# A change to a kernel

A Trainium2 kernel in raw Bass for eight cores. Each change is traced through the code before it is run; then its result is given, and at the end why.

## The inputs

From the reference program:

~~~python
kernel_name = 'mk_recurrent_d2_jaxref_r8_1193d6'
~~~

The reference program's inputs, by name, type and shape, before any split over the cores:

~~~text
L0_attn_x: float32 [2, 1024, 128]
L0_attn_wq: float32 [128, 128]
L0_attn_wk: float32 [128, 128]
L0_attn_wv: float32 [128, 128]
L0_attn_wo: float32 [128, 128]
L0_ffn_w_gate: float32 [352, 128]
L0_ffn_w_up: float32 [352, 128]
L0_ffn_w_down: float32 [128, 352]
L1_attn_w_qkvb: float32 [3088, 128]
L1_attn_w_o: float32 [128, 1024]
L1_attn_ln_g: float32 [128]
L1_attn_ln_b: float32 [128]
L1_ffn_Wr: float32 [128, 4]
L1_ffn_br: float32 [4]
L1_ffn_W1: float32 [4, 128, 512]
L1_ffn_b1: float32 [4, 512]
L1_ffn_W2: float32 [4, 512, 128]
L1_ffn_b2: float32 [4, 128]
~~~

## The kernel

This version passes the check below. Parts that the changes do not touch are left out, as marked.

~~~python
import concourse.bass as bass
from concourse import mybir
from contextlib import ExitStack
CORES = 8
P = 128
SEQS, SEQ, D = 2, 1024, 128
BLOCKS = SEQ // P
HALF = SEQ // 2
HB = BLOCKS // 2
CHUNKS = 4
CHUNK_TILES = [[(i, t) for i in (2 * n, 2 * n + 1) for t in range(SEQS)] for n in range(CHUNKS)]
DVE_TILES = (2, 0, 0, 0)
HEADS, DH = 16, 64
HD = HEADS * DH
FF0 = 352
BLK = 16
EXPERTS, FF1, TOPK = 4, 512, 2
FT = FF1 // P
NF = EXPERTS * FT
SMALL = HEADS + EXPERTS
NB = 3 * HD + SMALL
EPS = 1e-5
SCALE0 = float(D) ** -0.5
SCALE1 = float(DH) ** -0.5
def recurrent_d2_kernel(nc, x, w_attn0, w_gate_up, w_down, rope, w_qkvb, w_o, rows, w1, b1, w2, b2, out):
    fp32 = mybir.dt.float32
    ALU = mybir.AluOpType
    ACT = mybir.ActivationFunctionType
    X_AX = mybir.AxisListType.X
    STEP = 2.0 ** 22 - 4.0
    ctx = ExitStack()
    with ctx:
        def sb(name, shape, dt=fp32):
            return ctx.enter_context(nc.sbuf_tensor(name, shape, dt))
        def pb(name, shape):
            return ctx.enter_context(nc.psum_tensor(name, shape, fp32))
        def sem(name):
            return ctx.enter_context(nc.semaphore(name))
        X = sb("X", [P, BLOCKS, SEQS, D])
        XN_ROPE = sb("XN_ROPE", [P, 4 * SEQ])
        XNT = sb("XNT", [P, SEQS, BLOCKS, P])
        KCS = sb("KCS", [P, 2, SEQS, SEQ])
        PRT = sb("PRT", [P, 2, SEQS, SEQ])
        XN = XN_ROPE[:, 0:2 * SEQ].rearrange("p (i t d) -> p i t d", i=BLOCKS, t=SEQS)
        ROPE = XN_ROPE[:, 2 * SEQ:4 * SEQ].rearrange("p (m s) -> p m s", m=2)
        KC, KS = KCS[:, 0, :, :], KCS[:, 1, :, :]
        PR, PT = PRT[:, 0, :, :], PRT[:, 1, :, :]
        WA = sb("WA", [P, 6, D])
        WVO = sb("WVO", [P, D])
        WGU_ALL = sb("WGU", [P, 2 * 3 * D])
        WGU = WGU_ALL[:, :].rearrange("p (n c k) -> p n c k", n=2, c=3)
        WD = sb("WD", [P, FF0])
        WGUT = sb("WGUT", [P, 2, FF0])
        WDT = sb("WDT", [P, 3, D])
        WB = sb("WB", [P, NB])
        W1 = sb("W1", [P, EXPERTS * FF1])
        WO = sb("WO", [P, HD // P, D])
        ROWS = sb("ROWS", [P, 2 * D + EXPERTS])
        B1 = sb("B1", [P, NF])
# ... lines 60 to 71 left out
        QP = sb("QP", [P, 2, 2, SEQS, P])
        QR = sb("QR", [P, 2, SEQS, P])
        xq = sb("xq", [P, SEQS * D])
        xqT = sb("xqT", [P, SEQS, P])
        def quant_buffers(name, width):
            return [sb(f"{name}_{part}", [P, n]) for part, n in
                    (("amax", width // BLK), ("scale", width // BLK), ("twice", width // BLK), ("inv", width // BLK), ("size", width))]
# ... lines 79 to 87 left out
        AT = sb("AT", [P, SEQS, P])
# ... lines 89 to 96 left out
        ve1 = sb("ve1", [P, SEQS])
        rstd1 = sb("rstd1", [P, SEQS])
        x1n = sb("x1n", [P, SEQS, D])
        x1T = sb("x1T", [P, SEQS, P])
        tb = sb("tb", [P, SEQS, HEADS])
        sig = sb("sig", [P, SEQS, HEADS])
        nlg = sb("nlg", [P, SEQS, EXPERTS])
# ... lines 104 to 111 left out
        EX = XN_ROPE[:, :].rearrange("p (n c) -> p n c", n=4)
        F = KCS[:, :, :, :].rearrange("p m t s -> p (m t) s")
        PD = PRT[:, :, :, :].rearrange("p m t s -> p (m t) s")
# ... lines 115 to 118 left out
        nd = sb("nd", [P, 4, HEADS])
        zz = sb("zz", [P, 3, HEADS])
        rz = sb("rz", [P, 3, HEADS])
        cc = sb("cc", [P, 10, HEADS])
        OX = sb("OX", [P, HD])
        OV = WB[:, 0:2 * HD].rearrange("p (t c) -> p t c", t=SEQS)
        OT = XNT
        hT = sb("hT", [P, 8, SEQS * P])
        mo = sb("mo", [P, 2, SEQS, D])
# ... lines 128 to 136 left out
        R0 = pb("R0", [P, 1024])
        R1 = pb("R1", [P, 1024])
        HH = pb("HH", [P, 1024])
        YY = pb("YY", [P, 1024])
        XT_SLOTS = (R0[:, 0:512], R0[:, 512:1024], R1[:, 0:512], R1[:, 512:1024])
        K_SLOTS = (HH[:, 512:1024], YY[:, 0:512], R0[:, 0:512], R0[:, 512:1024])
        S_SLOTS = (R1, HH)
        HQ_SLOTS = (YY[:, 512:1024], R0[:, 512:1024])
        GU_SLOTS = (YY, R0)
        QK_SLOTS = (R1, R0, HH, R1)
        V_SLOTS = (YY, R0)
        DOWN = (YY[:, 0:D], HH[:, 512:512 + D])
        X1T_SLOTS = (R0[:, 0:P], HH[:, 2 * P:3 * P])
        SM = R0[:, 768:768 + SEQS * SMALL].rearrange("p (t c) -> p t c", t=SEQS)
        H = [HH[:, 0:256], HH[:, 512:768], R1[:, 0:256], R1[:, 512:768]] + [HH[:, f % 2 * 512:f % 2 * 512 + 256] for f in range(4, NF)]
        Y = [R1[:, k * 256:(k + 1) * 256] for k in range(EXPERTS)]
        OT_SLOTS = (HH, YY)
        WO_SLOTS = (R0[:, 0:D], R0[:, 512:512 + D])
        x_in = [sem(f"x_in{n}") for n in range(CHUNKS)]
        wgu_in, wd_in, wa_in = sem("wgu_in"), sem("wd_in"), sem("wa_in")
        rope_in = [sem(f"rope_in{h}") for h in range(2)]
        wb_in, w1_in, b1_in, w2_in = sem("wb_in"), sem("w1_in"), sem("b1_in"), sem("w2_in")
        wo_in, b2_in, rows_in = sem("wo_in"), sem("b2_in"), sem("rows_in")
        ident_zeroed, const_ready = sem("ident_zeroed"), sem("const_ready")
        dve_step = sem("dve_step")
# ... lines 162 to 176 left out
        gu_done, gate_tanh, h_read, hq_ready = sem("gu_done"), sem("gate_tanh"), sem("h_read"), sem("hq_ready")
        hqT_done, hqT_copied, down_done, down_tanh = sem("hqT_done"), sem("hqT_copied"), sem("down_done"), sem("down_tanh")
        x1_ready, var1_ready, rstd1_ready, x1n_ready = sem("x1_ready"), sem("var1_ready"), sem("rstd1_ready"), sem("x1n_ready")
        x1T_done, x1T_ready = sem("x1T_done"), sem("x1T_ready")
        small_done, beta_tanh, logits_read = sem("small_done"), sem("beta_tanh"), sem("logits_read")
        logits_ready, lexp_ready, gates_ready = sem("logits_ready"), sem("lexp_ready"), sem("gates_ready")
        qk_done, qk_relu, qk_exp, feat_ready = sem("qk_done"), sem("qk_relu"), sem("qk_exp"), sem("feat_ready")
        prod_ready = sem("prod_ready")
        v_done = sem("v_done")
        o0_ready, v1_read, o1_ready = sem("o0_ready"), sem("v1_read"), sem("o1_ready")
        oT_done, oT_copied, wo_done = sem("oT_done"), sem("oT_copied"), sem("wo_done")
        mlp1_done, hT_ready, mlp2_done = sem("mlp1_done"), sem("hT_ready"), sem("mlp2_done")
        gwT_done, gwT_copied, bias_done, bias_copied = sem("gwT_done"), sem("gwT_copied"), sem("bias_done"), sem("bias_copied")
# ... lines 190 to 192 left out
        block = ctx.enter_context(nc.Block())
        def by_head(ap):
            return ap.rearrange("p (h d) -> p h d", d=DH)
        def by_seq(ap):
            return ap.rearrange("p (t k) -> p t k", t=SEQS)
        def flat(ap):
            return ap.rearrange("p t d -> p (t d)")
        @block.sync
        def _(sp):
            for n in (0, 2):
                sp.dma_start(X[:, 2 * n:2 * n + 2, :, :], x[:, 2 * n:2 * n + 2, :, :]).then_inc(x_in[n], 16)
            sp.dma_start(WGU_ALL[:, :].rearrange("p (n c k) -> p n c k", n=2, c=3), w_gate_up).then_inc(wgu_in, 16)
            sp.dma_start(ROPE[:, :, 0:HALF], rope[:, :, 0:HALF]).then_inc(rope_in[0], 16)
            sp.dma_start(WD[:, :], w_down).then_inc(wd_in, 16)
            sp.dma_start(WB[:, :], w_qkvb).then_inc(wb_in, 16)
            sp.dma_start(W1[:, :].rearrange("p (e f) -> p e f", e=EXPERTS), w1.rearrange("e d f -> d e f")).then_inc(w1_in, 16)
            sp.dma_start(ROWS[:, :], rows).then_inc(rows_in, 16)
            sp.dma_start(B1[:, :], b1).then_inc(b1_in, 16)
            sp.dma_start(B2[:, :], b2).then_inc(b2_in, 16)
            sp.dma_start(W2[:, :, :], w2.rearrange("e (c p) d -> p (e c) d", p=P)).then_inc(w2_in, 16)
            sp.dma_start(WO[:, :, :], w_o).then_inc(wo_in, 16)
            for t in range(SEQS):
                sp.wait_ge(out_ready, t + 1)
                sp.dma_start(out[:, t, :], OUT[:, t, :]).then_inc(out_sent, 16)
            sp.wait_ge(out_sent, 16 * SEQS)
        @block.gpsimd
        def _(pool):
# ... lines 220 to 229 left out
            def chunk_rstd(n):
                cols = slice(4 * n, 4 * n + 4)
                pool.wait_ge(var_ready, n + 1)
                gp.tensor_tensor(rstd[:, cols], ve[:, cols], minus_half[:, :], ALU.pow).then_inc(rstd_ready, 1)
            for n in range(CHUNKS):
                chunk_rstd(n)
            pool.wait_ge(q_prod, 1)
            gp.tensor_tensor(QR[:, 0, :, :], QP[:, 0, 0, :, :], QP[:, 0, 1, :, :], ALU.add).then_inc(qr_ready, 1)
            pool.wait_ge(q_prod, 3)
            gp.tensor_tensor(QR[:, 1, :, :], QP[:, 1, 0, :, :], QP[:, 1, 1, :, :], ALU.subtract).then_inc(qr_ready, 1)
            for t in range(SEQS):
                pool.wait_ge(var1_ready, t + 1)
                gp.tensor_tensor(rstd1[:, t:t + 1], ve1[:, t:t + 1], minus_half[:, 0:1], ALU.pow).then_inc(rstd1_ready, 1)
            def product(n, f0, f1):
                pool.wait_ge(feat_ready, max(f0, f1) + 1)
                gp.tensor_tensor(PD[:, n, :], F[:, f0, :], F[:, f1, :], ALU.mult).then_inc(prod_ready, 1)
            product(0, 0, 1)
            product(1, 1, 2)
            product(3, 1, 3)
            product(2, 2, 3)
            def rstd_out(t):
                pool.wait_ge(var2_ready, t + 1)
                gp.tensor_tensor(rstd2[:, t:t + 1], ve2[:, t:t + 1], minus_half[:, 0:1], ALU.pow).then_inc(rstd2_ready, 1)
            for t in range(SEQS):
                rstd_out(t)
        @block.scalar
        def _(act):
# ... lines 257 to 263 left out
            def normalise(n):
                act.wait_ge(nmr_ready, n + 1)
                for i, t in CHUNK_TILES[n][DVE_TILES[n]:]:
                    col = 2 * i + t
                    sc.activation(XN[:, i, t, :], X[:, i, t, :], ACT.Identity, bias=nmr[:, col:col + 1],
                                  scale=rstd[:, col:col + 1]).then_inc(xn_act, 1)
            def copy_xnT(n):
                act.wait_ge(xnT_done, n + 1)
                sc.activation(XNT[:, :, 2 * n:2 * n + 2, :], XT_SLOTS[n].rearrange("p (t i k) -> p t i k", t=SEQS, i=2),
                              ACT.Copy).then_inc(xnT_ready, 1)
            def size(q, src, b0, width):
                return sc.activation(q[4][:, b0:b0 + width], src, ACT.Abs, scale=STEP)
            def size_weights():
                act.wait_ge(w_scaled, 1)
                size(q_w, WGU_ALL[:, :], 0, 2 * 3 * D).then_inc(w_sized, 1)
            def size_w_down():
                act.wait_ge(d_scaled, 1)
                size(q_d, WD[:, :], 0, FF0).then_inc(d_sized, 1)
            def size_hidden(t):
                act.wait_ge(h_scaled, t + 1)
                size(q_h, sg[:, t, :], t * FF0, FF0).then_inc(h_sized, 1)
# ... lines 285 to 294 left out
            act.wait_ge(wvo_done, 1)
            sc.activation(WVO[:, :], YY[:, 896:1024], ACT.Copy).then_inc(wvo_ready, 1)
            size_weights()
            act.wait_ge(xqT_done, 1)
            sc.activation(xqT[:, :, :].rearrange("p t k -> p (t k)"), YY[:, 512:768], ACT.Copy).then_inc(xqT_copied, 1)
            def copy_wguT(k, n):
                act.wait_ge(wguT_done, k + 1)
                sc.activation(WGUT[:, n, :], YY[:, n * 512:n * 512 + FF0], ACT.Copy).then_inc(wguT_copied, 1)
            size_w_down()
            copy_wguT(0, 0)
            copy_wguT(1, 1)
            def gate(t):
                act.wait_ge(gu_done, t + 1)
                sc.activation(tg[:, t, :], GU_SLOTS[t][:, 0:FF0], ACT.Tanh, scale=0.5).then_inc(gate_tanh, 1)
            def exp_scores(t, h):
                act.wait_ge(nmax_ready, t + 1)
                sc.activation(PR[:, t, h * HALF:h * HALF + HALF], S_SLOTS[t][:, h * 512:h * 512 + 512], ACT.Exp,
                              bias=nmax[:, t:t + 1], scale=SCALE0, accum_out=rsum[:, t, h:h + 1]).then_inc(p_ready, 1)
            def copy_pT(t):
                act.wait_ge(pT_done, 2 * t + 1)
                sc.activation(PT[:, t, 0:HALF], S_SLOTS[t][:, 0:512], ACT.Copy).then_inc(pT_copied, 1)
            def copy_at(t):
                act.wait_ge(at_done, t + 1)
                sc.activation(AT[:, t, :], S_SLOTS[t][:, 0:P], ACT.Copy).then_inc(at_copied, 1)
            def copy_pT1(t):
                act.wait_ge(pT_done, 2 * t + 2)
                sc.activation(PT[:, t, HALF:SEQ], S_SLOTS[t][:, 512:1024], ACT.Copy).then_inc(pT_copied, 1)
            def copy_hidden(t):
                act.wait_ge(hqT_done, t + 1)
                sc.activation(hqT[:, 0:2, t, :], HQ_SLOTS[t][:, 0:2 * P].rearrange("p (c k) -> p c k", c=2), ACT.Copy).then_inc(hqT_copied, 1)
                sc.activation(hqT[0:96, 2, t, :], HQ_SLOTS[t][0:96, 2 * P:3 * P], ACT.Copy).then_inc(hqT_copied, 1)
            def tanh_down(t):
                act.wait_ge(down_done, t + 1)
                sc.activation(td[:, t, :], DOWN[t], ACT.Tanh, scale=0.5).then_inc(down_tanh, 1)
            def copy_x1T(t):
                act.wait_ge(x1T_done, t + 1)
                sc.activation(x1T[:, t, :], X1T_SLOTS[t], ACT.Copy).then_inc(x1T_ready, 1)
            gate(0)
            exp_scores(0, 0)
            exp_scores(0, 1)
            size_hidden(0)
            gate(1)
            copy_pT(0)
            copy_pT1(0)
            act.wait_ge(wdT_done, 1)
            sc.activation(WDT[:, 0:2, :].rearrange("p c d -> p (c d)"), YY[:, D:3 * D], ACT.Copy).then_inc(wdT_copied, 1)
            sc.activation(WDT[0:96, 2, :], YY[0:96, 3 * D:4 * D], ACT.Copy).then_inc(wdT_copied, 1)
            exp_scores(1, 0)
            exp_scores(1, 1)
# ... lines 344 to 353 left out
            def relu(n):
                act.wait_ge(qk_done, n + 1)
                sc.activation(EX[:, n, :], QK_SLOTS[n][:, :], ACT.Relu, scale=-1.0).then_inc(qk_relu, 1)
            def exp(n):
                act.wait_ge(qk_relu, n + 1)
                sc.activation(EX[:, n, :], EX[:, n, :], ACT.Exp, scale=-1.0).then_inc(qk_exp, 1)
# ... lines 360 to 374 left out
            def copy_oT(t, half):
                act.wait_ge(oT_done, 2 * t + half + 1)
                sc.activation(OT[:, t, 4 * half:4 * half + 4, :].rearrange("p c k -> p (c k)"),
                              OT_SLOTS[t][:, half * 512:half * 512 + 512], ACT.Copy).then_inc(oT_copied, 1)
            for f in range(NF):
                act.wait_ge(mlp1_done, f + 1)
                if f >= 8:
                    act.wait_ge(mlp2_done, f // FT - 1)
                sc.activation(hT[:, f % 8, :], H[f], ACT.Gelu, bias=B1[:, f:f + 1]).then_inc(hT_ready, 1)
            act.wait_ge(gwT_done, 1)
            sc.activation(gwT[:, :, :], by_seq(HH[0:EXPERTS, 0:256]), ACT.Copy).then_inc(gwT_copied, 1)
            act.wait_ge(bias_done, 1)
            sc.activation(mo[:, 1, :, :], by_seq(HH[:, 512:768]), ACT.Copy).then_inc(bias_copied, 1)
            for t in range(SEQS):
                for half in range(2):
                    copy_oT(t, half)
            act.wait_ge(moe_summed, 1)
            sc.activation(tm[:, :, :], mo[:, 1, :, :], ACT.Tanh).then_inc(moe_tanh, 1)
        @block.vector
        def _(dve):
            v = nc.vector
            steps = [0]
            def mark(ins):
                steps[0] += 1
                ins.then_inc(dve_step, 1)
                return steps[0]
            def need(step):
                dve.wait_ge(dve_step, step)
            def link(ins):
                need(mark(ins))
            def blocks(ap):
                return ap.rearrange("p (n k) -> p n k", k=BLK)
            def one_statistic(col):
                return v.bn_stats(st[:, col, :], X[:, col // 2, col % 2, :])
            def statistics(n):
                dve.wait_ge(x_in[n], 16)
                for col in range(4 * n, 4 * n + 4):
                    last = one_statistic(col)
                return mark(last)
            def moments(n, step):
                need(step)
                for col in range(4 * n, 4 * n + 4):
                    last = v.bn_aggr(mv[:, col, :], st[:, col, :])
                link(last)
                v.tensor_scalar(ve[:, 4 * n:4 * n + 4], mv[:, 4 * n:4 * n + 4, 1], EPS, None, ALU.add).then_inc(var_ready, 1)
            def normalise(n):
                dve.wait_ge(rstd_ready, n + 1)
                cols = slice(4 * n, 4 * n + 4)
                v.scalar_tensor_tensor(nmr[:, cols], mv[:, cols, 0], -1.0, rstd[:, cols], ALU.mult, ALU.mult).then_inc(nmr_ready, 1)
                for i, t in CHUNK_TILES[n][:DVE_TILES[n]]:
                    col = 2 * i + t
                    v.tensor_scalar(XN[:, i, t, :], X[:, i, t, :], mv[:, col, 0:1], rstd[:, col:col + 1],
                                    ALU.subtract, ALU.mult).then_inc(xn_dve, 1)
            def block_max(q, src, b):
                return v.tensor_reduce(q[0][:, b], blocks(src), axis=X_AX, op=ALU.max, apply_absolute_value=True)
            def block_scale(q, b):
                return v.tensor_scalar(q[1][:, b], q[0][:, b], 1.0 / 6.0, 1e-12, ALU.mult, ALU.max)
            def block_inverse(q, b):
                return v.reciprocal(q[3][:, b], q[1][:, b])
            def times(q, part, dst, src, b):
                n = b.stop - b.start
                return v.tensor_tensor(blocks(dst), blocks(src), q[part][:, b].unsqueeze(2).broadcast_to([P, n, BLK]), ALU.mult)
            def rounded(q, a, e):
                return v.scalar_tensor_tensor(a, q[4][:, e], 1.5 * STEP, a, ALU.max, ALU.subtract)
# ... lines 439 to 468 left out
            Q = HH[:, 0:512].rearrange("p (m t k) -> p m t k", m=2, t=SEQS)
# ... lines 470 to 477 left out
            def chunk(n):
                return slice(2 * n * P, 2 * n * P + 2 * P)
            def roped(n, table, dst):
                dve.wait_ge(k_done, n + 1)
                dve.wait_ge(rope_in[n // 2], 16)
                return v.tensor_tensor(dst[:, :, chunk(n)], by_seq(K_SLOTS[n]),
                                       ROPE[:, table, chunk(n)].unsqueeze(1).broadcast_to([P, SEQS, 2 * P]), ALU.mult)
            def cosine(n):
                roped(n, 0, KC).then_inc(kc_ready, 1)
            def sine(n):
                roped(n, 1, KS).then_inc(ks_ready, 1)
# ... lines 489 to 526 left out
            def half_max(t, h):
                dve.wait_ge(scores_done, ((1, 3), (2, 4))[t][h])
                return mark(v.tensor_reduce(smax[:, t, h:h + 1], S_SLOTS[t][:, h * 512:h * 512 + 512], axis=X_AX, op=ALU.max))
            def row_max(t, step):
                need(step)
                v.tensor_scalar(nmax[:, t:t + 1], smax[:, t, 0:1], smax[:, t, 1:2], -SCALE0, ALU.max, ALU.mult).then_inc(nmax_ready, 1)
# ... lines 533 to 535 left out
            def silu(t):
                dve.wait_ge(gate_tanh, t + 1)
                return mark(v.scalar_tensor_tensor(sg[:, t, :], tg[:, t, :], 1.0, GU_SLOTS[t][:, 0:FF0], ALU.add, ALU.mult))
            def times_up(t):
                v.tensor_tensor(sg[:, t, :], sg[:, t, :], GU_SLOTS[t][:, 512:512 + FF0], ALU.mult).then_inc(h_read, 1)
            nb = FF0 // BLK
            b, e = [slice(t * nb, t * nb + nb) for t in range(SEQS)], [slice(t * FF0, t * FF0 + FF0) for t in range(SEQS)]
            def half_scales(t):
                ins = v.tensor_scalar(q_h[2][:, b[t]], q_h[0][:, b[t]], 1.0 / 6.0, 2e-12, ALU.mult, ALU.max)
                step = mark(ins)
                v.tensor_scalar(q_h[1][:, b[t]], q_h[0][:, b[t]], 0.5 / 6.0, 1e-12, ALU.mult, ALU.max)
                return step
            def half_inverse(t):
                return v.reciprocal(q_h[3][:, b[t]], q_h[2][:, b[t]])
# ... lines 550 to 584 left out
            def ffn_gated(t):
                dve.wait_ge(down_tanh, t + 1)
                return mark(v.scalar_tensor_tensor(g0[:, t, :], td[:, t, :], 1.0, DOWN[t], ALU.add, ALU.mult))
            def attention_gated(t):
                dve.wait_ge(s_done, t + 1)
                return mark(v.scalar_tensor_tensor(g0[:, t, :], S_SLOTS[t][:, P:2 * P], rinv[:, t:t + 1], g0[:, t, :], ALU.mult, ALU.mult))
            def residual(t):
                v.scalar_tensor_tensor(x1[:, t, :], g0[:, t, :], 0.5, X[:, 0, t, :], ALU.mult, ALU.add).then_inc(x1_ready, 1)
            def variance(t):
                dve.wait_ge(x1_ready, t + 1)
                link(v.bn_stats(st1[:, t, :], x1[:, t, :]))
                link(v.bn_aggr(mv1[:, t, :], st1[:, t, :]))
                v.tensor_scalar(ve1[:, t:t + 1], mv1[:, t, 1:2], EPS, None, ALU.add).then_inc(var1_ready, 1)
            def normalise1(t):
                dve.wait_ge(rstd1_ready, t + 1)
                v.tensor_scalar(x1n[:, t, :], x1[:, t, :], mv1[:, t, 0:1], rstd1[:, t:t + 1], ALU.subtract,
                                ALU.mult).then_inc(x1n_ready, 1)
            k0 = ffn_gated(0)
            need(k0)
            need(kr)
            need(attention_gated(0))
# ... lines 606 to 613 left out
            kr = mark(v.reciprocal(rinv[:, 1:2], rall[:, 1:2]))
            need(k1)
            times(q_h, 1, sg[:, 1, :], sg[:, 1, :], b[1]).then_inc(hq_ready, 1)
            need(ffn_gated(1))
            need(kr)
            need(attention_gated(1))
            residual(1)
            variance(1)
            normalise1(1)
            def features(n):
                dve.wait_ge(qk_exp, n + 1)
                v.scalar_tensor_tensor(F[:, n, :], QK_SLOTS[n][:, :], 0.0, EX[:, n, :], ALU.max, ALU.add).then_inc(feat_ready, 1)
            def sum_features(n):
                dve.wait_ge(feat_ready, n + 1)
                return mark(v.tensor_reduce(fs[:, n, :], by_head(F[:, n, :]), axis=X_AX, op=ALU.add))
            def dot(n, k):
                dve.wait_ge(prod_ready, k)
                return mark(v.tensor_reduce(dots[:, n, :], by_head(PD[:, n, :]), axis=X_AX, op=ALU.add))
            def weigh(dst, values, coef):
                return v.tensor_tensor(by_head(dst), by_head(values),
                                       cc[:, coef, :].unsqueeze(2).broadcast_to([P, HEADS, DH]), ALU.mult)
            features(0)
            s0 = sum_features(0)
            features(1)
            s1 = sum_features(1)
            dve.wait_ge(small_done, 1)
# ... lines 640 to 684 left out
            k3 = mark(v.tensor_tensor(cc[:, 3, :], nd[:, 3, :], rz[:, 1, :], ALU.mult))
            k8 = mark(v.scalar_tensor_tensor(cc[:, 8, :], sig[:, 0, :], SCALE1 / (1 + EPS), rz[:, 2, :], ALU.mult, ALU.mult))
            need(k9)
            k0 = mark(v.tensor_tensor(cc[:, 0, :], cc[:, 9, :], nd[:, 0, :], ALU.mult))
            need(k3)
            k5 = mark(v.tensor_tensor(cc[:, 5, :], cc[:, 4, :], cc[:, 3, :], ALU.mult))
            need(k0)
            dve.wait_ge(v_done, 1)
            weigh(OV[:, 0, :], V_SLOTS[0][:, :], 0).then_inc(o0_ready, 1)
            dve.wait_ge(lexp_ready, 2)
            k = mark(v.scalar_tensor_tensor(wsel[:, :, :], rank[:, :, :], float(TOPK), lexp[:, :, :], ALU.is_lt, ALU.mult))
            need(k5)
# ... lines 697 to 707 left out
            v.scalar_tensor_tensor(gw[:, :, :], wsel[:, :, :], 0.5, wsum[:, :].unsqueeze(2).broadcast_to([P, SEQS, EXPERTS]),
                                   ALU.mult, ALU.mult).then_inc(gates_ready, 1)
            need(k2)
            k = mark(weigh(OX[:, :], V_SLOTS[0][:, :], 2))
            dve.wait_ge(v_done, 2)
            weigh(OV[:, 1, :], V_SLOTS[1][:, :], 1).then_inc(v1_read, 1)
            need(k)
            dve.wait_ge(v1_read, 1)
            for half in range(2):
                cols = slice(half * 512, half * 512 + 512)
                v.tensor_tensor(OV[:, 1, cols], OV[:, 1, cols], OX[:, cols], ALU.add).then_inc(o1_ready, 1)
            def weigh_expert(ex):
                for t in range(SEQS):
                    y = Y[ex][:, t * D:(t + 1) * D]
                    ins = v.scalar_tensor_tensor(mo[:, ex % 2, t, :], y, gw[:, t, ex:ex + 1], mo[:, (ex + 1) % 2, t, :],
                                                 ALU.mult, ALU.add)
                return ins
# ... lines 725 to 732 left out
            def attended(t):
                dve.wait_ge(wo_done, t + 1)
                return mark(v.tensor_tensor(y1[:, t, :], WO_SLOTS[t], x1n[:, t, :], ALU.add))
            def statistic2(t):
                return mark(v.bn_stats(st2[:, t, :], y1[:, t, :]))
            def moments2(t):
                return mark(v.bn_aggr(mv2[:, t, :], st2[:, t, :]))
            def variance2(t):
                v.tensor_scalar(ve2[:, t:t + 1], mv2[:, t, 1:2], EPS, None, ALU.add).then_inc(var2_ready, 1)
            def centred(t):
                return mark(v.scalar_tensor_tensor(yn[:, t, :], y1[:, t, :], mv2[:, t, 0:1], gscale[:, t, :], ALU.subtract, ALU.mult))
            def result(t):
                dve.wait_ge(rstd2_ready, t + 1)
                v.scalar_tensor_tensor(OUT[:, t, :], yn[:, t, :], rstd2[:, t:t + 1], gbias[:, t, :], ALU.mult, ALU.add).then_inc(out_ready, 1)
# ... lines 747 to 771 left out
        def _(pe):
# ... lines 773 to 777 left out
            def transpose_xn(n):
                for tile in range(4):
                    i, t = tile // 2, tile % 2
                    before = sum(DVE_TILES[:n])
                    if tile < DVE_TILES[n]:
                        pe.wait_ge(xn_dve, before + tile + 1)
                    else:
                        pe.wait_ge(xn_act, 4 * n - before + tile - DVE_TILES[n] + 1)
                    last = tr(XT_SLOTS[n][:, (2 * t + i) * P:(2 * t + i + 1) * P], XN[:, 2 * n + i, t, :], ident[:, :])
                last.then_inc(xnT_done, 1)
            def keys(n):
                pe.wait_ge(xnT_ready, n + 1)
                mm(K_SLOTS[n], WA[:, 2, :], XNT[:, :, 2 * n:2 * n + 2, :], start=True, stop=True).then_inc(k_done, 1)
# ... lines 791 to 804 left out
            def transpose_xq():
                pe.wait_ge(wvo_ready, 1)
                pe.wait_ge(xq_ready, 1)
                for t in range(SEQS):
                    last = tr(YY[:, 512 + t * P:512 + (t + 1) * P], xq[:, t * P:(t + 1) * P], ident[:, :])
                last.then_inc(xqT_done, 1)
            def scores(h, t):
                pe.wait_ge(qr_ready, 2)
                pe.wait_ge(kc_ready, 2 * h + 2)
                pe.wait_ge(ks_ready, 2 * h + 2)
                cols = slice(h * HALF, h * HALF + HALF)
                mm(S_SLOTS[t][:, h * 512:h * 512 + 512], QR[:, 0, t, :], KC[:, t, cols], start=True, stop=False)
                mm(S_SLOTS[t][:, h * 512:h * 512 + 512], QR[:, 1, t, :], KS[:, t, cols], start=False, stop=True).then_inc(scores_done, 1)
            def transpose_gate_up(n):
                pe.wait_ge(wgu_quant, 1)
                for c in range(3):
                    w = min(P, FF0 - c * P)
                    last = tr(YY[:, n * 512 + c * P:n * 512 + c * P + w], WGU[0:w, n, c, :], ident[0:w, 0:w])
                last.then_inc(wguT_done, 1)
            def gate_up(t):
                for n in range(2):
                    last = mm(GU_SLOTS[t][:, n * 512:n * 512 + FF0], xqT[:, t, :], WGUT[:, n, :], start=True, stop=True)
                last.then_inc(gu_done, 1)
# ... lines 828 to 838 left out
            def transpose_p(t, h):
                pe.wait_ge(p_ready, 2 * t + h + 1)
                for i in range(HB):
                    last = tr(S_SLOTS[t][:, h * 512 + i * P:h * 512 + (i + 1) * P],
                              PR[:, t, h * HALF + i * P:h * HALF + (i + 1) * P], ident[:, :])
                last.then_inc(pT_done, 1)
            def attend(t):
                for i in range(BLOCKS):
                    if i % HB == 0:
                        pe.wait_ge(pT_copied, 2 * t + i // HB + 1)
                    last = mm(S_SLOTS[t][:, 0:P], XN[:, i, t, :], PT[:, t, i * P:(i + 1) * P], start=i == 0, stop=i == BLOCKS - 1)
                last.then_inc(at_done, 1)
            def attention_out(t):
                pe.wait_ge(at_copied, t + 1)
                mm(S_SLOTS[t][:, P:2 * P], AT[:, t, :], WVO[:, :], start=True, stop=True).then_inc(s_done, 1)
            def transpose_hidden(t):
                pe.wait_ge(hq_ready, t + 1)
                for n in range(3):
                    w = min(P, FF0 - n * P)
                    last = tr(HQ_SLOTS[t][0:w, n * P:(n + 1) * P], sg[:, t, n * P:n * P + w], ident[:, :])
                last.then_inc(hqT_done, 1)
            def down(t):
                pe.wait_ge(hqT_copied, 2 * t + 2)
                for n in range(3):
                    w = min(P, FF0 - n * P)
                    last = mm(DOWN[t], hqT[0:w, n, t, :], WDT[0:w, n, :], start=n == 0, stop=n == 2)
                last.then_inc(down_done, 1)
            def transpose_x1n(t):
                pe.wait_ge(x1n_ready, t + 1)
                tr(X1T_SLOTS[t], x1n[:, t, :], ident[:, :]).then_inc(x1T_done, 1)
            def transpose_w_down():
                pe.wait_ge(wd_quant, 1)
                pe.wait_ge(h_read, 1)
                for c in range(3):
                    w = min(P, FF0 - c * P)
                    last = tr(YY[0:w, (c + 1) * D:(c + 2) * D], WD[:, c * P:c * P + w], ident[:, :])
                last.then_inc(wdT_done, 1)
            def project(t, col, R, m):
                return mm(R[:, m * 512:m * 512 + 512], x1T[:, t, :], WB[:, col + m * 512:col + m * 512 + 512], start=True, stop=True)
            transpose_p(0, 0)
            transpose_p(0, 1)
            transpose_w_down()
# ... lines 881 to 888 left out
            transpose_x1n(0)
            attention_out(1)
            transpose_hidden(1)
            pe.wait_ge(wb_in, 16)
            pe.wait_ge(x1T_ready, 1)
            project(0, 0, QK_SLOTS[0], 0)
            down(1)
            project(0, 0, QK_SLOTS[0], 1).then_inc(qk_done, 1)
            project(0, HD, QK_SLOTS[1], 0)
            project(0, HD, QK_SLOTS[1], 1).then_inc(qk_done, 1)
            def values(t, half):
                return project(t, 2 * HD, V_SLOTS[t], half)
            values(0, 0)
            transpose_x1n(1)
            values(0, 1).then_inc(v_done, 1)
            pe.wait_ge(x1T_ready, 2)
            project(1, 0, QK_SLOTS[2], 0)
            project(1, 0, QK_SLOTS[2], 1).then_inc(qk_done, 1)
            pe.wait_ge(feat_ready, 1)
            project(1, HD, QK_SLOTS[3], 0)
            project(1, HD, QK_SLOTS[3], 1).then_inc(qk_done, 1)
            pe.wait_ge(feat_ready, 2)
            for t in range(SEQS):
                last = mm(SM[:, t, :], x1T[:, t, :], WB[:, 3 * HD:], start=True, stop=True)
            last.then_inc(small_done, 1)
            values(1, 0)
            pe.wait_ge(logits_read, 1)
            values(1, 1).then_inc(v_done, 1)
            def mlp1(f):
                if f < 4:
                    pe.wait_ge(feat_ready, (3, 3, 4, 4)[f])
                else:
                    pe.wait_ge(hT_ready, f - 3 if f < 6 else f - 1)
                mm(H[f], W1[:, f * P:(f + 1) * P], x1T[:, :, :].rearrange("p t k -> p (t k)"),
                   start=True, stop=True).then_inc(mlp1_done, 1)
            def mlp2(ex, quarter):
                t, half = quarter // 2, quarter % 2
                y = Y[ex][:, t * D:(t + 1) * D]
                first = ex * FT + half * FT // 2
                for f in range(first, first + FT // 2):
                    pe.wait_ge(hT_ready, max(f + 1, 4))
                    last = mm(y, hT[:, f % 8, t * P:(t + 1) * P], W2[:, f, :], start=f == ex * FT, stop=f == (ex + 1) * FT - 1)
                if quarter == 3:
                    last.then_inc(mlp2_done, 1)
            def moe(f0, f1):
                for f in range(f0, f1):
                    if f < NF:
                        mlp1(f)
                    if f > FT:
                        mlp2((f - FT - 1) // FT, (f - FT - 1) % FT)
            def transpose_heads(t):
                for n in range(HD // P):
                    if t == 0:
                        pe.wait_ge(o0_ready, 1)
                    else:
                        pe.wait_ge(o1_ready, n // 4 + 1)
                    last = tr(OT_SLOTS[t][:, n * P:(n + 1) * P], OV[:, t, n * P:(n + 1) * P], ident[:, :])
                    if n % 4 == 3:
                        last.then_inc(oT_done, 1)
            def heads_out(t):
                pe.wait_ge(oT_copied, 2 * t + 2)
                for n in range(HD // P):
                    last = mm(WO_SLOTS[t], OT[:, t, n, :], WO[:, n, :], start=n == 0, stop=n == HD // P - 1)
                last.then_inc(wo_done, 1)
            pe.wait_ge(w1_in, 16)
            moe(0, FT + 1)
            pe.wait_ge(w2_in, 16)
            moe(FT + 1, NF)
            pe.wait_ge(gates_ready, 1)
            pe.wait_ge(hT_ready, NF - 1)
            for t in range(SEQS):
                last = tr(HH[0:EXPERTS, t * P:(t + 1) * P], gw[:, t, :], ident[:, :])
            last.then_inc(gwT_done, 1)
            moe(NF, NF + 1)
            pe.wait_ge(gwT_copied, 1)
            pe.wait_ge(b2_in, 16)
            for t in range(SEQS):
                last = mm(HH[:, 512 + t * D:512 + (t + 1) * D], gwT[:, t, :], B2[:, :], start=True, stop=True)
            last.then_inc(bias_done, 1)
            moe(NF + 1, NF + FT + 1)
            pe.wait_ge(bias_copied, 1)
            transpose_heads(0)
            transpose_heads(1)
# ... lines 972 to 975 left out
def kernel(**inputs):
# ... lines 977 to 1001 left out
    for core in range(CORES):
# ... lines 1003 to 1006 left out
    args = [nc.dram_tensor(f"in_{name}", maps[0][f"in_{name}"].shape, mybir.dt.from_np(maps[0][f"in_{name}"].dtype),
                           kind="ExternalInput").ap() for name in order]
    args.append(nc.dram_tensor("out_dram", (P, SEQS, D), mybir.dt.float32, kind="ExternalOutput").ap())
# ... lines 1010 to 1014 left out
~~~

## The check

Each version is built for the chip and then run in the instruction-level simulator with its race detector on. The run must end, and the outputs must be finite and agree with the reference within bounds. A version can fail by a data race, a semaphore race, a deadlock, NaN or inf, wrong values, a read of memory that it has not written, or a refusal by the build. The simulator fills memory that was never written with NaN and refuses most reads of bytes that still belong to an earlier tile.

## Change 1, to the kernel above

~~~diff
--- before.py
+++ after.py
@@ -24,6 +24,7 @@
 SCALE1 = float(DH) ** -0.5
 def recurrent_d2_kernel(nc, x, w_attn0, w_gate_up, w_down, rope, w_qkvb, w_o, rows, w1, b1, w2, b2, out):
     fp32 = mybir.dt.float32
+    f32r = mybir.dt.float32r
     ALU = mybir.AluOpType
     ACT = mybir.ActivationFunctionType
     X_AX = mybir.AxisListType.X
@@ -52,8 +53,12 @@
         WD = sb("WD", [P, FF0])
         WGUT = sb("WGUT", [P, 2, FF0])
         WDT = sb("WDT", [P, 3, D])
-        WB = sb("WB", [P, NB])
-        W1 = sb("W1", [P, EXPERTS * FF1])
+        WB_RAW = sb("WB_RAW", [P, NB])
+        WB = sb("WB", [P, NB], f32r)
+        WB_HIGH = sb("WB_HIGH", [P, NB], f32r)
+        W1_RAW = sb("W1_RAW", [P, EXPERTS * FF1])
+        W1 = sb("W1", [P, EXPERTS * FF1], f32r)
+        W1_HIGH = sb("W1_HIGH", [P, EXPERTS * FF1], f32r)
         WO = sb("WO", [P, HD // P, D])
         ROWS = sb("ROWS", [P, 2 * D + EXPERTS])
         B1 = sb("B1", [P, NF])
@@ -97,7 +102,7 @@
         ve1 = sb("ve1", [P, SEQS])
         rstd1 = sb("rstd1", [P, SEQS])
         x1n = sb("x1n", [P, SEQS, D])
-        x1T = sb("x1T", [P, SEQS, P])
+        x1T = sb("x1T", [P, 3, SEQS, P], f32r)
         tb = sb("tb", [P, SEQS, HEADS])
         sig = sb("sig", [P, SEQS, HEADS])
         nlg = sb("nlg", [P, SEQS, EXPERTS])
@@ -120,8 +125,8 @@
         zz = sb("zz", [P, 3, HEADS])
         rz = sb("rz", [P, 3, HEADS])
         cc = sb("cc", [P, 10, HEADS])
-        OX = sb("OX", [P, HD])
-        OV = WB[:, 0:2 * HD].rearrange("p (t c) -> p t c", t=SEQS)
+        OX = W1_RAW[:, 0:HD]
+        OV = WB_RAW[:, 0:2 * HD].rearrange("p (t c) -> p t c", t=SEQS)
         OT = XNT
         hT = sb("hT", [P, 8, SEQS * P])
         mo = sb("mo", [P, 2, SEQS, D])
@@ -146,7 +151,7 @@
         QK_SLOTS = (R1, R0, HH, R1)
         V_SLOTS = (YY, R0)
         DOWN = (YY[:, 0:D], HH[:, 512:512 + D])
-        X1T_SLOTS = (R0[:, 0:P], HH[:, 2 * P:3 * P])
+        X1T_SLOTS = (R0[:, 0:P], HH[:, 6 * P:7 * P])
         SM = R0[:, 768:768 + SEQS * SMALL].rearrange("p (t c) -> p t c", t=SEQS)
         H = [HH[:, 0:256], HH[:, 512:768], R1[:, 0:256], R1[:, 512:768]] + [HH[:, f % 2 * 512:f % 2 * 512 + 256] for f in range(4, NF)]
         Y = [R1[:, k * 256:(k + 1) * 256] for k in range(EXPERTS)]
@@ -155,6 +160,8 @@
         x_in = [sem(f"x_in{n}") for n in range(CHUNKS)]
         wgu_in, wd_in, wa_in = sem("wgu_in"), sem("wd_in"), sem("wa_in")
         rope_in = [sem(f"rope_in{h}") for h in range(2)]
+        high_ready = sem("high_ready")
+        low_summed, low_ready = ([sem(f"{name}{n}") for n in range(4)] for name in ("low_summed", "low_ready"))
         wb_in, w1_in, b1_in, w2_in = sem("wb_in"), sem("w1_in"), sem("b1_in"), sem("w2_in")
         wo_in, b2_in, rows_in = sem("wo_in"), sem("b2_in"), sem("rows_in")
         ident_zeroed, const_ready = sem("ident_zeroed"), sem("const_ready")
@@ -177,7 +184,7 @@
         gu_done, gate_tanh, h_read, hq_ready = sem("gu_done"), sem("gate_tanh"), sem("h_read"), sem("hq_ready")
         hqT_done, hqT_copied, down_done, down_tanh = sem("hqT_done"), sem("hqT_copied"), sem("down_done"), sem("down_tanh")
         x1_ready, var1_ready, rstd1_ready, x1n_ready = sem("x1_ready"), sem("var1_ready"), sem("rstd1_ready"), sem("x1n_ready")
-        x1T_done, x1T_ready = sem("x1T_done"), sem("x1T_ready")
+        x1T_done, x1T_high, x1T_low = sem("x1T_done"), sem("x1T_high"), sem("x1T_low")
         small_done, beta_tanh, logits_read = sem("small_done"), sem("beta_tanh"), sem("logits_read")
         logits_ready, lexp_ready, gates_ready = sem("logits_ready"), sem("lexp_ready"), sem("gates_ready")
         qk_done, qk_relu, qk_exp, feat_ready = sem("qk_done"), sem("qk_relu"), sem("qk_exp"), sem("feat_ready")
@@ -204,8 +211,8 @@
             sp.dma_start(WGU_ALL[:, :].rearrange("p (n c k) -> p n c k", n=2, c=3), w_gate_up).then_inc(wgu_in, 16)
             sp.dma_start(ROPE[:, :, 0:HALF], rope[:, :, 0:HALF]).then_inc(rope_in[0], 16)
             sp.dma_start(WD[:, :], w_down).then_inc(wd_in, 16)
-            sp.dma_start(WB[:, :], w_qkvb).then_inc(wb_in, 16)
-            sp.dma_start(W1[:, :].rearrange("p (e f) -> p e f", e=EXPERTS), w1.rearrange("e d f -> d e f")).then_inc(w1_in, 16)
+            sp.dma_start(WB_RAW[:, :], w_qkvb).then_inc(wb_in, 16)
+            sp.dma_start(W1_RAW[:, :].rearrange("p (e f) -> p e f", e=EXPERTS), w1.rearrange("e d f -> d e f")).then_inc(w1_in, 16)
             sp.dma_start(ROWS[:, :], rows).then_inc(rows_in, 16)
             sp.dma_start(B1[:, :], b1).then_inc(b1_in, 16)
             sp.dma_start(B2[:, :], b2).then_inc(b2_in, 16)
@@ -237,6 +244,20 @@
             gp.tensor_tensor(QR[:, 0, :, :], QP[:, 0, 0, :, :], QP[:, 0, 1, :, :], ALU.add).then_inc(qr_ready, 1)
             pool.wait_ge(q_prod, 3)
             gp.tensor_tensor(QR[:, 1, :, :], QP[:, 1, 0, :, :], QP[:, 1, 1, :, :], ALU.subtract).then_inc(qr_ready, 1)
+            def add_high(n, RAW, HIGH, c0, c1):
+                pool.wait_ge(high_ready, n + 1)
+                gp.dma_start(out=RAW[:, c0:c1], in_=HIGH[:, c0:c1].bitcast(fp32), accum_op=ALU.add).then_inc(low_summed[n], 16)
+            def low_part(n, W, RAW, c0, c1):
+                pool.wait_ge(low_summed[n], 16)
+                gp.dma_start(out=W[:, c0:c1], in_=RAW[:, c0:c1]).then_inc(low_ready[n], 16)
+            add_high(0, WB_RAW, WB_HIGH, 0, HD)
+            add_high(1, WB_RAW, WB_HIGH, HD, 2 * HD)
+            low_part(0, WB, WB_RAW, 0, HD)
+            add_high(2, WB_RAW, WB_HIGH, 2 * HD, NB)
+            low_part(1, WB, WB_RAW, HD, 2 * HD)
+            add_high(3, W1_RAW, W1_HIGH, 0, EXPERTS * FF1)
+            low_part(2, WB, WB_RAW, 2 * HD, NB)
+            low_part(3, W1, W1_RAW, 0, EXPERTS * FF1)
             for t in range(SEQS):
                 pool.wait_ge(var1_ready, t + 1)
                 gp.tensor_tensor(rstd1[:, t:t + 1], ve1[:, t:t + 1], minus_half[:, 0:1], ALU.pow).then_inc(rstd1_ready, 1)
@@ -300,6 +321,12 @@
             def copy_wguT(k, n):
                 act.wait_ge(wguT_done, k + 1)
                 sc.activation(WGUT[:, n, :], YY[:, n * 512:n * 512 + FF0], ACT.Copy).then_inc(wguT_copied, 1)
+            def high_part(RAW, HIGH, c0, c1):
+                return sc.activation(HIGH[:, c0:c1], RAW[:, c0:c1], ACT.Copy, scale=-1.0)
+            act.wait_ge(wb_in, 16)
+            high_part(WB_RAW, WB_HIGH, 0, HD).then_inc(high_ready, 1)
+            high_part(WB_RAW, WB_HIGH, HD, 2 * HD).then_inc(high_ready, 1)
+            high_part(WB_RAW, WB_HIGH, 2 * HD, NB).then_inc(high_ready, 1)
             size_w_down()
             copy_wguT(0, 0)
             copy_wguT(1, 1)
@@ -328,8 +355,11 @@
                 sc.activation(td[:, t, :], DOWN[t], ACT.Tanh, scale=0.5).then_inc(down_tanh, 1)
             def copy_x1T(t):
                 act.wait_ge(x1T_done, t + 1)
-                sc.activation(x1T[:, t, :], X1T_SLOTS[t], ACT.Copy).then_inc(x1T_ready, 1)
+                sc.activation(x1T[:, 0, t, :], X1T_SLOTS[t], ACT.Copy, scale=-1.0).then_inc(x1T_high, 1)
+                sc.activation(x1T[:, 1, t, :], X1T_SLOTS[t], ACT.Copy).then_inc(x1T_high, 1)
             gate(0)
+            act.wait_ge(w1_in, 16)
+            high_part(W1_RAW, W1_HIGH, 0, EXPERTS * FF1).then_inc(high_ready, 1)
             exp_scores(0, 0)
             exp_scores(0, 1)
             size_hidden(0)
@@ -599,6 +629,9 @@
                 dve.wait_ge(rstd1_ready, t + 1)
                 v.tensor_scalar(x1n[:, t, :], x1[:, t, :], mv1[:, t, 0:1], rstd1[:, t:t + 1], ALU.subtract,
                                 ALU.mult).then_inc(x1n_ready, 1)
+            def low_x1T(t):
+                dve.wait_ge(x1T_high, 2 * t + 2)
+                v.scalar_tensor_tensor(x1T[:, 2, t, :], X1T_SLOTS[t], -1.0, x1T[:, 1, t, :].bitcast(fp32), ALU.mult, ALU.add).then_inc(x1T_low, 1)
             k0 = ffn_gated(0)
             need(k0)
             need(kr)
@@ -614,6 +647,7 @@
             kr = mark(v.reciprocal(rinv[:, 1:2], rall[:, 1:2]))
             need(k1)
             times(q_h, 1, sg[:, 1, :], sg[:, 1, :], b[1]).then_inc(hq_ready, 1)
+            low_x1T(0)
             need(ffn_gated(1))
             need(kr)
             need(attention_gated(1))
@@ -633,6 +667,7 @@
                 return v.tensor_tensor(by_head(dst), by_head(values),
                                        cc[:, coef, :].unsqueeze(2).broadcast_to([P, HEADS, DH]), ALU.mult)
             features(0)
+            low_x1T(1)
             s0 = sum_features(0)
             features(1)
             s1 = sum_features(1)
@@ -708,7 +743,7 @@
             v.scalar_tensor_tensor(gw[:, :, :], wsel[:, :, :], 0.5, wsum[:, :].unsqueeze(2).broadcast_to([P, SEQS, EXPERTS]),
                                    ALU.mult, ALU.mult).then_inc(gates_ready, 1)
             need(k2)
-            k = mark(weigh(OX[:, :], V_SLOTS[0][:, :], 2))
+            k = mark(weigh(OX, V_SLOTS[0][:, :], 2))
             dve.wait_ge(v_done, 2)
             weigh(OV[:, 1, :], V_SLOTS[1][:, :], 1).then_inc(v1_read, 1)
             need(k)
@@ -873,8 +908,23 @@
                     w = min(P, FF0 - c * P)
                     last = tr(YY[0:w, (c + 1) * D:(c + 2) * D], WD[:, c * P:c * P + w], ident[:, :])
                 last.then_inc(wdT_done, 1)
-            def project(t, col, R, m):
-                return mm(R[:, m * 512:m * 512 + 512], x1T[:, t, :], WB[:, col + m * 512:col + m * 512 + 512], start=True, stop=True)
+            def project(t, col, R, m, part):
+                W = WB if part == 1 else WB_HIGH
+                return mm(R[:, m * 512:m * 512 + 512], x1T[:, part, t, :], W[:, col + m * 512:col + m * 512 + 512],
+                          start=part == 0, stop=part == 2)
+            def project_both(t, col, R):
+                for part in range(3):
+                    if part == 2:
+                        pe.wait_ge(x1T_low, t + 1)
+                    for m in range(2):
+                        last = project(t, col, R, m, part)
+                return last
+            def project_half(t, col, R, m):
+                for part in range(3):
+                    if part == 2:
+                        pe.wait_ge(x1T_low, t + 1)
+                    last = project(t, col, R, m, part)
+                return last
             transpose_p(0, 0)
             transpose_p(0, 1)
             transpose_w_down()
@@ -889,27 +939,28 @@
             transpose_x1n(0)
             attention_out(1)
             transpose_hidden(1)
-            pe.wait_ge(wb_in, 16)
-            pe.wait_ge(x1T_ready, 1)
-            project(0, 0, QK_SLOTS[0], 0)
+            pe.wait_ge(low_ready[0], 16)
+            pe.wait_ge(x1T_high, 2)
+            project_both(0, 0, QK_SLOTS[0]).then_inc(qk_done, 1)
             down(1)
-            project(0, 0, QK_SLOTS[0], 1).then_inc(qk_done, 1)
-            project(0, HD, QK_SLOTS[1], 0)
-            project(0, HD, QK_SLOTS[1], 1).then_inc(qk_done, 1)
+            pe.wait_ge(low_ready[1], 16)
+            project_both(0, HD, QK_SLOTS[1]).then_inc(qk_done, 1)
             def values(t, half):
-                return project(t, 2 * HD, V_SLOTS[t], half)
+                return project_half(t, 2 * HD, V_SLOTS[t], half)
+            pe.wait_ge(low_ready[2], 16)
             values(0, 0)
             transpose_x1n(1)
             values(0, 1).then_inc(v_done, 1)
-            pe.wait_ge(x1T_ready, 2)
-            project(1, 0, QK_SLOTS[2], 0)
-            project(1, 0, QK_SLOTS[2], 1).then_inc(qk_done, 1)
+            pe.wait_ge(x1T_high, 4)
+            project_half(1, 0, QK_SLOTS[2], 0)
+            project_half(1, 0, QK_SLOTS[2], 1).then_inc(qk_done, 1)
             pe.wait_ge(feat_ready, 1)
-            project(1, HD, QK_SLOTS[3], 0)
-            project(1, HD, QK_SLOTS[3], 1).then_inc(qk_done, 1)
+            project_both(1, HD, QK_SLOTS[3]).then_inc(qk_done, 1)
             pe.wait_ge(feat_ready, 2)
             for t in range(SEQS):
-                last = mm(SM[:, t, :], x1T[:, t, :], WB[:, 3 * HD:], start=True, stop=True)
+                for part in range(3):
+                    W = WB if part == 1 else WB_HIGH
+                    last = mm(SM[:, t, :], x1T[:, part, t, :], W[:, 3 * HD:], start=part == 0, stop=part == 2)
             last.then_inc(small_done, 1)
             values(1, 0)
             pe.wait_ge(logits_read, 1)
@@ -919,8 +970,11 @@
                     pe.wait_ge(feat_ready, (3, 3, 4, 4)[f])
                 else:
                     pe.wait_ge(hT_ready, f - 3 if f < 6 else f - 1)
-                mm(H[f], W1[:, f * P:(f + 1) * P], x1T[:, :, :].rearrange("p t k -> p (t k)"),
-                   start=True, stop=True).then_inc(mlp1_done, 1)
+                for part in range(3):
+                    W = W1 if part == 1 else W1_HIGH
+                    last = mm(H[f], W[:, f * P:(f + 1) * P], x1T[:, part, :, :].rearrange("p t k -> p (t k)"),
+                              start=part == 0, stop=part == 2)
+                last.then_inc(mlp1_done, 1)
             def mlp2(ex, quarter):
                 t, half = quarter // 2, quarter % 2
                 y = Y[ex][:, t * D:(t + 1) * D]
@@ -950,7 +1004,7 @@
                 for n in range(HD // P):
                     last = mm(WO_SLOTS[t], OT[:, t, n, :], WO[:, n, :], start=n == 0, stop=n == HD // P - 1)
                 last.then_inc(wo_done, 1)
-            pe.wait_ge(w1_in, 16)
+            pe.wait_ge(low_ready[3], 16)
             moe(0, FT + 1)
             pe.wait_ge(w2_in, 16)
             moe(FT + 1, NF)
~~~

### Trace

1. The hunks in diff order:
 - `f32r` is added.
 - `WB_RAW`/`WB`/`WB_HIGH` and `W1_RAW`/`W1`/`W1_HIGH` replace `WB` and `W1`.
 - `x1T` gains a part axis of 3, in f32r.
 - `OX` becomes `W1_RAW[:, 0:HD]`, and `OV` moves to `WB_RAW`.
 - `X1T_SLOTS[1]` moves to `HH[:, 768:896]`.
 - Semaphores `high_ready`, `low_summed[4]` and `low_ready[4]` are added; `x1T_ready` splits into `x1T_high` and `x1T_low`.
 - The SP loads target the RAW buffers.
 - Pool gains four accumulating DMAs and four casting DMAs before `rstd1`.
 - ACT gains four `high_part` copies, and `copy_x1T` writes two parts.
 - DVE gains `low_x1T(0)` and `low_x1T(1)`.
 - PE projections, SM and `mlp1` become three-part sums; the waits change to match.

2. Arithmetic. `high_part` writes HIGH = -wh. The accumulating DMA makes RAW = w - wh = wl, and `low_part` puts wl in `WB`/`W1`. `copy_x1T` writes part 0 = -xh and part 1 = xh. `low_x1T` computes `X1T_SLOTS[t]` * -1 + xh = -xl. Part 0 gives (-xh)(-wh), part 1 gives xh·wl, and part 2 gives (-xl)(-wh). The sum is x·w without xl·wl. The signs agree, and the dropped term is second order.

3. Are the new operands legal? `add_high` bitcasts HIGH to fp32, so it accumulates without a cast. `low_part` writes f32r from fp32, which is a cast. The Trainium skill's DMA page ties both accumulate and cast to GpSimd issue, and Pool issues both. Rows hold 1024, 1024, 1044 and 2048 elements, and the page gives 2048 as the CCE maximum, so the W1 row is exactly at it. `low_x1T` has one PSUM input and one SBUF input. Both matmul operands are f32r and outputs stay at 512 columns or fewer.

4. Space. Growth is 2·12368 + 2·8192 + 2048 - 4096 = 39072 bytes per partition. Some allocations lie in left-out lines, so the total cannot be formed here.

5. Weight chain. ACT waits `wb_in` 16 and increments `high_ready` to 1, 2, 3; after `w1_in` it reaches 4. Pool's `add_high(n)` waits n+1, so ACT's read of RAW is over before the accumulate writes it. `low_part(n)` waits `low_summed[n]` 16, so the sum has landed before it is read. The column ranges 0:1024, 1024:2048 and 2048:3092 are disjoint. Each DMA has its own semaphore, so no wait can be met by another DMA's increments.

6. Can Pool's new section deadlock? `high_ready` 4 needs ACT to pass `gate(0)`, hence `gu_done`. The gate matmuls use `xqT` and `WGUT`, which do not depend on `rstd1` or later Pool work. `qr_ready` 2 is issued before the new section, so scores proceed. No cycle shows.

7. `low_x1T(0)` on DVE sits after `hq_ready` 2 and waits `x1T_high` 2. PE has already queued `transpose_x1n(0)`, and `transpose_hidden(1)` needs only that earlier `hq_ready`. PE then waits `x1T_low` 1 before part 2 into R1. `down(1)` follows, and DVE reaches `ffn_gated(1)` after `low_x1T(0)`. ACT's exact call order is in left-out lines. In the old code `down(1)` came after a wait on `x1T_ready`, so `tanh_down(1)` could not precede `copy_x1T(0)`. The cycle suspicion closes there.

8. X1T slot lifetimes. Slot 0 is R0 bank 0; its next PE write is `project_both(0, HD, QK_SLOTS[1])`, issued after PE waited `x1T_low` 1. Slot 1 is HH bank 1. `project_half(1, 0, QK_SLOTS[2], 0)` writes HH bank 0 and waits `x1T_low` 2 before its part 2; only the next call writes bank 1. DVE's read is therefore over. `DOWN[1]` shares that bank, but `ffn_gated(1)` precedes `x1n_ready` 2, so its readers are finished before `transpose_x1n(1)`.

9. `low_x1T(1)` follows `features(0)`, which needs `qk_exp` 1. `qk_done` 1 comes from PE before any wait for `x1T_low` 2, so PE and DVE do not block each other in the printed lines.

10. Accumulation groups. `project_both` interleaves m = 0 and m = 1, which lie in different 2 KiB banks. The PSUM page says a `first_mm` clears only its own bank. SM finishes t = 0 before t = 1 starts. Each `mlp1` finishes three parts before another start; for f ≥ 4 it alternates HH banks, while the Y sums stand in R1. No partial sum is cleared.

11. The aliases come next. `OV[:, 0, :]` and `OV[:, 1, :]` overlay WB_RAW 0:1024 and 1024:2048, last read by `low_part(0)` and `low_part(1)`. PE waits `low_ready[0]` and `low_ready[1]` before the projections that raise `qk_done` and later `v_done`, and DVE waits `v_done` before writing OV. That is ordered.

12. `OX` overlays W1_RAW 0:1024. Its last earlier reader is `low_part(3, W1, W1_RAW, 0, EXPERTS * FF1)`, which covers 0:2048. DVE writes it in `weigh(OX, V_SLOTS[0][:, :], 2)`. What orders that write after the DMA's read? The DMA signals only `low_ready[3]`. The sole waiter is PE's `pe.wait_ge(low_ready[3], 16)`, which stands before `moe(0, FT + 1)` and after `values(1, 1).then_inc(v_done, 1)`. So even `v_done` 2 is raised before that wait.

13. Can another path carry it? DVE has waited `small_done`, `v_done` 1, `lexp_ready` 2 and `prod_ready`. The first two come from PE before the wait. ACT's part of `lexp_ready` precedes its printed MLP loop and so carries no `mlp1` result. `prod_ready` comes from Pool after it issued `low_part(3)`, but the DMA page says data has landed only at the full completion semaphore. Pool never waits `low_ready[3]`. `low_ready` is a new name, so no unchanged left-out line waits on it. DVE's left-out lines before OX could help only by waiting on an MLP result, and the printed MLP consumers come later. In the old code `OX` was its own buffer, so this hazard is new.

14. In time the W1 DMA probably ends long before OX is written, so values would likely be right. The ordering is still missing: a DVE write against an in-flight DMA read of W1_RAW[:, 0:1024]. Deadlock and wrong values find no support in the printed lines; f32r handling in the builder and the space total are lesser risks. The forecast is that the race detector reports a data race on W1_RAW between `low_part(3)` and the OX write.

Verdict before the run: it fails with a data race (chance of passing: 27 in 100).

### Result

The version failed with a data race.

~~~text
RaceCondition: Single-core race (core 0)
WRITE(W1_RAW) without proper synchronization with prior op READ(W1_RAW) that updates low_ready3 to 16, but this WRITE only waited on low_ready3 >= 0. The prior op is SDMA packets on SWDGE queue 0 (qPoolDynamic) engines 0,1,2,3,4,5,6,7,8,9,10,11,12,13,14,15 (#7 on engine 0).
Prior Instruction I-109 :  PL DMACopy wait:S[low_summed3]>=16 out=[dt.float32r@W1_set:[[2048, 128], [1, 2048]]] in=[dt.float32@W1_RAW_set:[[2048, 128], [1, 2048]]] queue=qPoolDynamic mode=Copy oob_is_err=True cce_op=AluOpType.bypass single_packet=False ant_dge_precooked=False  update:S[low_ready3]+=16
Current Instruction I-611 : DVE TensorTensor wait:S[dve_step]>=82 out=[dt.float32@W1_RAW_set:[[2048, 128], [1, 1024]]] in=[dt.float32@YY_set:[[1024, 128], [1, 1024]], dt.float32@cc_set+32:[[160, 128], [1, 16], [0, 64]]] op=AluOpType.mult  update:S[dve_step]++1
~~~

## Trying a fix

Step 12 found this fault: I-109 is `low_part(3, ...)`, whose read signals only `low_ready3`, and I-611 is the DVE write of `OX`, which observed 0 of its 16. DVE must wait for 16 at that write, the only reuse of `W1_RAW`.

~~~diff
--- before.py
+++ after.py
@@ -744,4 +744,5 @@
                                    ALU.mult, ALU.mult).then_inc(gates_ready, 1)
             need(k2)
+            dve.wait_ge(low_ready[3], 16)
             k = mark(weigh(OX, V_SLOTS[0][:, :], 2))
             dve.wait_ge(v_done, 2)
~~~

The full count of 16 puts the whole DMA read before the `OX` write. Pool issues `low_part(3, ...)` before its `rstd1` work, which DVE has already consumed, so the wait should close no cycle. The `OV` writes already follow `low_ready[0]` and `low_ready[1]` through PE and `v_done`. The build got past the space total. What remains is a race later than I-611 or a value error from the split, both less likely than a pass. Chance of passing: 89 in 100.

The patched version passed the check.

The pass confirms that DVE's wait for the full `low_ready[3]` count closes the race without a deadlock and that no later fault was hidden; the patched version was not run on a chip. It cures the fault and keeps the whole change. DVE now stops there if the W1 DMA is late. The same wait on PE before `values(0, 1)`, carried by `v_done` 1, should also order the write, but was not run.

## Why change 1 failed

The rule is on the Trainium skill's DMA page: only the full 16 shows that a DMA is done, and its issue shows nothing about its reads. Before the change `OX` had separate storage, so its write needed no order after any DMA.

A chip has no ordering here either: a DMA still reading could put DVE's products into `W1`. Whether it would really be that late is not run.

The trace in hindsight. The forecast was right. Step 12 decided it, with the overlap on `W1_RAW` and the sole waiter on `low_ready[3]`; step 13 ruled out `prod_ready` as a carrier.

The build and the complete run of the patched version settle what steps 3, 4 and 14 left open about f32r operands and space. In the same run the values agree, and no deadlock or further race shows.

Steps 7 and 13 leaned on left-out lines for ACT's call order, for where `lexp_ready` is raised, and for DVE's calls of `dot`, which wait on `prod_ready`; DVE's wait on `lexp_ready` itself is printed. Step 14's timing remark is a guess that the runs do not test.

To carry over. When a scratch buffer is re-aliased onto a buffer that a DMA reads, check that a compute engine that newly writes there waits, directly or through another engine, on that DMA's full completion count; a signal that the issuing engine sends after the issue, without having waited for that count, does not carry it.
